# A change to a kernel

A Trainium2 kernel in raw Bass. Each change is traced through the code before it is run; then its result is given, and at the end why.

## The inputs

The reference program's inputs, by name, type and shape:

~~~text
L0_attn_x: float32 [16, 256, 128]
L0_attn_W_qkv: float32 [384, 128]
L0_attn_W_out: float32 [128, 128]
L0_ffn_centroids: float32 [16, 128]
L0_ffn_expert_biases: float32 [16]
L0_ffn_Wr: float32 [16, 128, 128]
L0_ffn_br: float32 [16, 128]
L0_ffn_Ws: float32 [2, 128, 128]
L0_ffn_bs: float32 [2, 128]
L1_attn_ln_gamma: float32 [128]
L1_attn_ln_beta: float32 [128]
L1_attn_w_qkv: float32 [128, 3072]
L1_attn_w_out: float32 [1024, 128]
L1_ffn_w1_w: float32 [512, 128]
L1_ffn_w1_s: float32 [512]
L1_ffn_w2_w: float32 [512, 128]
L1_ffn_w2_s: float32 [512]
L1_ffn_h1_w: float32 [512, 512]
L1_ffn_h1_s: float32 [512]
L1_ffn_h2_w: float32 [512, 512]
L1_ffn_h2_s: float32 [512]
L1_ffn_w3_w: float32 [128, 512]
L1_ffn_w3_s: float32 [128]
~~~

## The kernel

This version passes the check below. Parts that the changes do not touch are left out, as marked.

~~~python
import concourse.bass as bass
from concourse import mybir
from contextlib import ExitStack
def block_kernel(nc, x, w, const, out):
    F32 = mybir.dt.float32
    U32 = mybir.dt.uint32
    ALU = mybir.AluOpType
    ACT = mybir.ActivationFunctionType
    AX = mybir.AxisListType
    P = 128
    SEQS, LEN, E = x.shape
    T = LEN // P
    EPS = 1e-5
    LA_GROUPS, LA_PER_GROUP, LA_D = 4, 4, 8
    LA_HEADS = LA_GROUPS * LA_PER_GROUP
    EXPERTS, PER_BANK = 16, 4
    UNITS_B = T * EXPERTS // PER_BANK
    HEADS, D = 16, 64
    PAIRS = HEADS // 2
    INNER = HEADS * D
    BLK = 512
# ... lines 22 to 27 stand in the diff
        def sb(name, shape, dt=F32):
            return ctx.enter_context(nc.sbuf_tensor(name, shape, dt))
        def sem(name):
            return ctx.enter_context(nc.semaphore(name))
        X = sb("X", [P, SEQS * T, E])
        XnT = sb("XnT", [P, SEQS * LEN])
        U = sb("U", [P, SEQS * T, E])
        xT = sb("xT", [P, 2, LEN])
        stat = sb("stat", [P, T, 6])
# ... lines 37 to 43 stand in the diff
        ident = sb("ident", [P, P])
        tri = sb("tri", [P, P])
        hm = sb("hm", [P, LA_PER_GROUP])
        gm = sb("gm", [P, LA_GROUPS])
        sm = sb("sm", [P, LA_HEADS, LA_D + 1])
        iota = sb("iota", [P, EXPERTS])
        half = sb("half", [2, P])
        rope = sb("rope", [P, T, 2, 2, D])
        la_qkv = sb("la_qkv", [P, 3 * E])
        la_out = sb("la_out", [P, E])
        centT = sb("centT", [P, EXPERTS])
        ebias = sb("ebias", [P, EXPERTS])
        WrT = sb("WrT", [P, EXPERTS * E])
        br = sb("br", [EXPERTS, E])
        WsT = sb("WsT", [P, 2, E])
        Wsh = sb("Wsh", [P, E])
        bs = sb("bs", [2, E])
        gb = sb("gb", [P, 2])
        w_qkv = sb("w_qkv", [P, 3 * INNER])
        w_out = sb("w_out", [P, PAIRS, E])
# ... lines 64 to 67 left out
        w3T = sb("w3T", [P, HID_T, E])
# ... lines 69 to 71 left out
        s3 = sb("s3", [P, E])
        WORK = 2 * (2 * PAIRS * LEN + T * INNER) + 3 * 2 * LEN * 2 + 2 * PAIRS * LEN + 6 * BLK + 8 * HEADS
        work = sb("work", [P, WORK])
        top = [0]
        def carve(*shape):
            n = 1
            for s in shape:
                n *= s
            a = work[:, top[0]:top[0] + n]
            top[0] += n
            assert top[0] <= WORK
            names = "abcde"[:len(shape)]
            if len(shape) > 1:
                a = a.rearrange(f"p ({' '.join(names)}) -> p {' '.join(names)}",
                                **{c: s for c, s in zip(names, shape)})
            return a
        bank = [ctx.enter_context(nc.psum_tensor(f"bank{b}", [P, BLK], F32)) for b in range(8)]
# ... lines 89 to 96 stand in the diff
        x_ready = [sem(f"x_ready{l}") for l in range(LAYERS)]
        a_qk, a_v = sem("a_qk"), sem("a_v")
        y_ready = [sem(f"y_ready{l}") for l in range(LAYERS)]
        n_stats = [sem(f"n_stats{r}") for r in range(5)]
        n_rstd = [sem(f"n_rstd{r}") for r in range(5)]
        n_yn = [sem(f"n_yn{r}") for r in range(5)]
        n_x = [sem(f"n_x{r}") for r in range(5)]
        n_xn = [sem(f"n_xn{r}") for r in range(5)]
        n_u = [sem(f"n_u{r}") for r in range(5)]
        n_tp = [sem(f"n_tp{r}") for r in range(5)]
        n_xnT = [sem(f"n_xnT{r}") for r in range(5)]
        v_chain = [sem(f"v_chain{r}") for r in range(5)]
        p_chain = [sem(f"p_chain{r}") for r in range(5)]
        def reached(count):
            return max(count, 0) if isinstance(count, int) else count
        def at_most_all(count):
            return min(count, SEQS) if isinstance(count, int) else count
        def wait_apart(eng, s, value, held, held_value):
            if not isinstance(value, int):
                eng.lower_val(value)
            eng.wait_ge(held, held_value)
            eng.wait_ge(s, value)
        def i_is(i, *ns):
            return isinstance(i, int) and i in ns
        class Chain:
            def __init__(self, eng, s, per_step):
                self.eng, self.s, self.n = eng, s, per_step
            def begin(self, i):
                self.i, self.k = i, 0
            def mark(self, ins):
                ins.then_inc(self.s, 1)
                self.k += 1
# ... lines 129 to 135 stand in the diff
            for i in range(peeled):
                step(i, i % 2)
            with eng.Fori(peeled // 2, SEQS // 2 - 1) as j:
                for p in range(2):
# ... lines 140 to 149 stand in the diff
            return (buf[:, bass.ds(i * T + t, 1), :] if not isinstance(i, int)
                    else buf[:, i * T + t:i * T + t + 1, :])
        def seq_cols(buf, i):
            return buf[:, bass.ds(i * LEN, LEN)] if not isinstance(i, int) else buf[:, i * LEN:(i + 1) * LEN]
        POST = [0, 1, 1, 1, 1]
        PRE = [1, 1, 2, 1, 0]
        ROUNDS = [a + b for a, b in zip(POST, PRE)]
        def norm_vector(dve, r, ch, y_of, y_count=1):
            def stats(i, k, src):
                for t in range(T):
                    ch.mark(nc.vector.bn_stats(stat[:, t, :], src(t)))
                ch.need_apart()
                for t in range(T):
                    ins = nc.vector.bn_aggr(mv[:, t, :], stat[:, t, :])
# ... lines 164 to 167 left out
            def post_apply(i, p):
                dve.wait_ge(n_rstd[r], i * ROUNDS[r] + 1)
                dve.wait_ge(n_x[r], reached(i))
                for t in range(T):
                    ins = nc.vector.tensor_scalar(yn[:, t, :], y_of(p)[:, t, :], mv[:, t, 0:1],
                                                  rstd[:, t:t + 1], ALU.subtract, ALU.mult)
                ins.then_inc(n_yn[r], 1)
            def pre_stats(k):
                def piece(i, p):
                    if k == 0:
                        if r:
                            dve.wait_ge(n_x[r], i + 1)
                        stats(i, k, lambda t: tile_of(X, i, t).rearrange("p a e -> p (a e)"))
# ... lines 181 to 184 left out
            def pre_apply(k):
                final = k == PRE[r] - 1
                def piece(i, p):
                    dve.wait_ge(n_rstd[r], i * ROUNDS[r] + POST[r] + k + 1)
# ... lines 189 to 192 left out
                    for t in range(T):
                        src = tile_of(X, i, t).rearrange("p a e -> p (a e)") if k == 0 else xa[:, t, :]
                        ins = nc.vector.tensor_scalar((xn if final else xa)[:, t, :], src, mv[:, t, 0:1],
                                                      rstd[:, t:t + 1], ALU.subtract, ALU.mult)
# ... lines 197 to 201 left out
            pieces = [post_stats, post_apply] if POST[r] else []
            for k in range(PRE[r]):
                pieces += [pre_stats(k), pre_apply(k)]
            return pieces
        def norm_marks(r):
            return T * ROUNDS[r] + (T if PRE[r] == 2 else 0)
        def norm_pool(pool, r, i, k):
# ... lines 209 to 215 stand in the diff
                nc.gpsimd.tensor_tensor(xs, xs, yn[:, :, :], ALU.add).then_inc(n_x[r], 1)
# ... lines 217 to 229 stand in the diff
            else:
                ins = nc.scalar.activation(seq_cols(XnT, i), NT, ACT.Copy)
            ins.then_inc(n_xnT[r], 1)
        def layer_begins(eng, l):
            eng.wait_ge(n_xnT[l], SEQS)
            if l == 1:
                eng.wait_ge(n_u[1], SEQS)
        def pool_xT(pool, l, i, p):
            last_use, per_seq = ((a_v, 1), (b_x, UNITS_B), (c_junit, JUNITS), (d_u, 2))[l]
            pool.wait_ge(last_use, reached(per_seq * (i - 1)))
            nc.gpsimd.tensor_copy(xT[:, p, :], seq_cols(XnT, i)).then_inc(x_ready[l], 1)
        top[0] = 0
        VA = LA_D + 1
        neg = carve(BLK)
        ex = carve(BLK)
        qk = carve(2, BLK)
        qblk = carve(2, LA_PER_GROUP, LEN)
        kblk = carve(2, LA_GROUPS, LEN)
# ... lines 248 to 254 left out
        o = carve(T, E)
        oT = carve(LEN)
        QKB, TB, NB = bank[1], bank[2], bank[3]
        KTB = TB[:, 256:256 + P]
        STB = TB[:, 256:256 + LA_HEADS * VA]
        SC = bank[4:8]
        N = NB[:, 0:T * LA_HEADS * VA]
        NH = N.rearrange("p (h c) -> p h c", c=VA)
        a_neg, a_exp, a_feat, a_qb, a_kb, a_va = (
            sem(n) for n in ("a_neg", "a_exp", "a_feat", "a_qb", "a_kb", "a_va"))
        a_s, a_m = sem("a_s"), sem("a_m")
        a_kt, a_ktok, a_sg, a_state = (sem(n) for n in ("a_kt", "a_ktok", "a_sg", "a_state"))
        a_nd, a_den, a_rden, a_o, a_ot, a_oT = (
            sem(n) for n in ("a_nd", "a_den", "a_rden", "a_o", "a_ot", "a_oT"))
        G4 = LA_GROUPS
        UNITS_A = 2 * LA_GROUPS
        def la_qk_tensor(pe, i, p):
            pe.wait_ge(x_ready[LA], i + 1)
            pe.wait_ge(a_feat, reached(i))
            nc.tensor.matmul(QKB[:, 0:LEN], la_qkv[:, 0:E], xT[:, p, :], start=True, stop=True)
            nc.tensor.matmul(QKB[:, LEN:2 * LEN], la_qkv[:, E:2 * E], xT[:, p, :], start=True, stop=True)\
                .then_inc(a_qk, 1)
        def la_v_tensor(pe, i, p):
            pe.wait_ge(x_ready[LA], i + 1)
            pe.wait_ge(a_state, reached(i))
            for t in range(T):
                ins = nc.tensor.matmul(TB[:, t * E:(t + 1) * E], xT[:, p, t * P:(t + 1) * P],
                                       la_qkv[:, 2 * E:3 * E], start=True, stop=True)
            ins.then_inc(a_v, 1)
        def la_feat_vector(dve, i, p, part):
            if part == 0:
# ... lines 286 to 288 left out
            else:
                dve.wait_ge(a_exp, i + 1)
                dve.wait_ge(a_nd, reached(G4 * (i - 1)))
                nc.vector.scalar_tensor_tensor(qk[:, p, :], QKB[:, :], 0.0, ex, ALU.max, ALU.add)\
# ... lines 293 to 303 left out
        def la_blocks_scalar(act, i, p):
# ... lines 305 to 309 left out
            for g in range(LA_GROUPS):
                nc.scalar.activation(kblk[:, p, g, :], qk[:, p, LEN:2 * LEN], ACT.Copy, scale=gm[:, g:g + 1])\
# ... lines 312 to 321 left out
        def la_mask_vector(dve, i, g, t):
            u = 2 * g + t
            tri4 = tri[:, :].rearrange("p (o l) -> p o l", o=1).to_broadcast([P, LA_PER_GROUP, P])
            dve.wait_ge(a_s, UNITS_A * i + u + 1)
            dve.wait_ge(a_nd, reached(G4 * i + g - 1))
            nc.vector.tensor_tensor(at[:, u % 4, :, :], SC[u % 4][:, :].rearrange("p (j l) -> p j l", j=LA_PER_GROUP),
                                    tri4, ALU.mult).then_inc(a_m, 1)
        def la_ktok_tensor(pe, i, p):
            pe.wait_ge(a_va, i + 1)
            pe.wait_ge(a_oT, reached(i - 1))
            pe.wait_ge(a_feat, i + 1)
            nc.tensor.transpose(KTB, qk[:, p, LEN:LEN + P], ident[:, :]).then_inc(a_kt, 1)
        def la_ktok_scalar(act, i):
            act.wait_ge(a_kt, i + 1)
            act.wait_ge(a_sg, reached(i))
            nc.scalar.activation(ktok, KTB, ACT.Copy).then_inc(a_ktok, 1)
# ... lines 338 to 340 left out
        def la_state_vector(dve, i):
            dve.wait_ge(a_sg, i + 1)
            dve.wait_ge(a_nd, reached(G4 * i))
            nc.vector.tensor_tensor(state, STB, sm[:, :, :].rearrange("p h c -> p (h c)"), ALU.mult)\
# ... lines 345 to 361 left out
        def la_divide_vector(dve, i):
# ... lines 363 to 368 left out
            nc.vector.tensor_tensor(
                o.rearrange("p t (h c) -> p (t h) c", c=LA_D), NH[:, :, 0:LA_D],
                rden.rearrange("p (h c) -> p h c", c=1).to_broadcast([P, T * LA_HEADS, LA_D]), ALU.mult)\
                .then_inc(a_o, 1)
        def la_turn_tensor(pe, i):
# ... lines 374 to 379 stand in the diff
        def la_turn_scalar(act, i):
            act.wait_ge(a_ot, i + 1)
            act.wait_ge(y_ready[LA], reached(i))
# ... lines 383 to 392 stand in the diff
        t8 = carve(T, 8)
        ixf = carve(T, 2)
        nm = carve(T)
        ez = carve(T, EXPERTS)
        zs = carve(T)
        e2 = carve(T, 2)
        rz = carve(T)
        g2 = carve(T, 2)
        oh = carve(2, T, EXPERTS)
# ... lines 402 to 407 stand in the diff
        b_z, b_nm, b_e, b_g, b_gt, b_gs, b_sh, b_acc = (
# ... lines 409 to 414 stand in the diff
            for t in range(T):
                ins = nc.tensor.matmul(RB[:, t * EXPERTS:(t + 1) * EXPERTS], xT[:, p, t * P:(t + 1) * P],
                                       centT[:, :], start=True, stop=True)
            ins.then_inc(b_z, 1)
        def moe_gates_tensor(pe, i, p):
            pe.wait_ge(b_g, i + 1)
            for t in range(T):
                ins = nc.tensor.transpose(RB[0:EXPERTS, 256 + t * P:256 + (t + 1) * P], gates[:, p, t, :],
                                          ident[:, :])
            ins.then_inc(b_gt, 1)
        MOE_ROUTER_MARKS = 13
        def moe_router_vector(dve, ch, i, p, part):
            if part == 0:
                dve.wait_ge(b_z, i + 1)
                bias = ebias[:, :].rearrange("p (o e) -> p o e", o=1).to_broadcast([P, T, EXPERTS])
                dve.wait_ge(b_e, reached(i))
                ch.mark(nc.vector.tensor_tensor(zr, RB[:, 0:T * EXPERTS].rearrange("p (t e) -> p t e", t=T),
                                                bias, ALU.add))
                ch.need_apart()
                for t in range(T):
                    ch.mark(nc.vector.max(t8[:, t, :], zr[:, t, :]))
                ch.need_apart()
                nc.vector.tensor_scalar(nm, t8[:, :, 0], -1.0, None, ALU.mult).then_inc(b_nm, 1)
                for t in range(T):
                    ch.mark(nc.vector.max_index(ix8[:, t, :], t8[:, t, :], zr[:, t, :]))
                ch.need()
                ch.mark(nc.vector.tensor_copy(ixf, ix8[:, :, 0:2]))
                return
            dve.wait_ge(b_e, i + 1)
            ch.mark(nc.vector.reciprocal(rz, zs))
            ch.need()
            for t in range(T):
                ch.mark(nc.vector.tensor_scalar(g2[:, t, :], e2[:, t, :], rz[:, t:t + 1], None, ALU.mult))
            ch.need()
            for t in range(T):
                for k in range(2):
                    ch.mark(nc.vector.tensor_scalar(oh[:, k, t, :], iota[:, :], ixf[:, t, k:k + 1],
                                                    g2[:, t, k:k + 1], ALU.is_equal, ALU.mult))
            ch.need()
            dve.wait_ge(b_gt, reached(i - 1))
            nc.vector.tensor_tensor(gates[:, p, :, :], oh[:, 0, :, :], oh[:, 1, :, :], ALU.add).then_inc(b_g, 1)
# ... lines 456 to 464 left out
        def moe_gates_scalar(act, i, p):
            act.wait_ge(b_gt, i + 1)
            act.wait_ge(b_sh, reached(i - 1))
# ... lines 468 to 474 stand in the diff
                nc.tensor.matmul(o, gT[:, p, t * P:(t + 1) * P], br[:, :], start=False, stop=False)
                ins = nc.tensor.matmul(o, half[:, :], bs[:, :], start=False, stop=True)
# ... lines 477 to 484 stand in the diff
        def moe_start_vector(dve, i, p):
            dve.wait_ge(b_sh, i + 1)
            for t in range(T):
                nc.vector.tensor_tensor(acc[:, p, t, :], SHB[:, t * E:(t + 1) * E],
                                        tile_of(U, i, t).rearrange("p a e -> p (a e)"), ALU.add)\
                    .then_inc(b_acc, 1)
        def moe_units_vector(dve, i, p, b, half_):
            if half_ == 0:
                for t in range(T):
                    dve.wait_ge(b_x, i * UNITS_B + b * T + t + 1)
            for k in range(half_ * PER_BANK // 2, (half_ + 1) * PER_BANK // 2):
# ... lines 496 to 508 stand in the diff
        V = carve(2, T, INNER)
        pr = carve(2, T, LEN)
        pn = carve(2, T, LEN)
        pT = carve(2, T, LEN)
        oTs = carve(2, PAIRS, LEN)
        rc = carve(2, BLK)
        rs_ = carve(2, BLK)
        rq = carve(2, BLK)
# ... lines 517 to 519 left out
        SB_, PB, OB, JB = bank[1:3], bank[3:5], bank[5], bank[6:8]
        c_s, c_max, c_exp, c_rec, c_pn, c_t, c_pte, c_v, c_oe = (
            sem(n) for n in ("c_s", "c_max", "c_exp", "c_rec", "c_pn", "c_t", "c_pte", "c_v", "c_oe"))
        c_junit = sem("c_junit")
        c_jv = sem("c_jv")
        c_js = sem("c_js")
        c_mul = sem("c_mul")
        c_rope = sem("c_rope")
# ... lines 528 to 535 left out
        place = {u: k for k, u in enumerate(order)}
# ... lines 537 to 540 left out
        def sa_unit_tensor(pe, i, p, unit):
# ... lines 542 to 548 left out
            if kind == "turn":
                pe.wait_ge(c_rope, i * ROPES + 4 * t + b + 1)
                for q in range(4):
                    ins = nc.tensor.transpose(bank_[:, q * P:(q + 1) * P], rq[:, b % 2, q * P:(q + 1) * P],
                                              ident[:, :])
            else:
                if k == 0:
                    pe.wait_ge(x_ready[SA], i + 1)
                ins = nc.tensor.matmul(bank_[:, :], xT[:, p, t * P:(t + 1) * P], w_qkv[:, b * BLK:(b + 1) * BLK],
                                       start=True, stop=True)
            ins.then_inc(c_junit, 1)
        def sa_unit_vector(dve, i, p, unit):
# ... lines 561 to 571 left out
            dst = [a[:, b % 2, :].rearrange("p (h s d) -> p h s d", s=2, d=D // 2) for a in (rc, rs_)]
            nc.vector.tensor_tensor(dst[0], src, table(0), ALU.mult)
            nc.vector.tensor_tensor(dst[1], src[:, :, ::-1, :], table(1), ALU.mult).then_inc(c_jv, 1)
        def sa_unit_pool(pool, i, p, unit):
# ... lines 576 to 581 left out
            back = 0 if b >= 2 or t > 0 else 1
            pool.wait_ge(c_junit, reached((i - back) * JUNITS + place[before] + 1))
            nc.gpsimd.tensor_tensor(rq[:, b % 2, :], rc[:, b % 2, :], rs_[:, b % 2, :], ALU.add)\
                .then_inc(c_rope, 1)
        def sa_unit_scalar(act, i, p, unit):
# ... lines 587 to 592 left out
            if kind == "v":
                dst = V[:, p, t, (b - 4) * BLK:(b - 3) * BLK]
                src = bank_[:, :]
            else:
                dst = (QT if b < 2 else KT)[:, p, 4 * (b % 2):4 * (b % 2) + 4, t * P:(t + 1) * P]
                src = bank_[:, :].rearrange("p (q l) -> p q l", q=4)
            nc.scalar.activation(dst, src, ACT.Copy).then_inc(c_js, 1)
# ... lines 600 to 609 left out
        def sa_max_vector(dve, i, h):
# ... lines 611 to 614 left out
            nc.vector.tensor_reduce(nmax[:, h, :], SB_[h % 2][:, :].rearrange("p (t k) -> p t k", t=T),
                                    AX.X, ALU.max, negate=True).then_inc(c_max, 1)
# ... lines 617 to 659 left out
        def sa_pv_scalar(act, i, p, h):
            act.wait_ge(c_v, i * HEADS + h + 1)
            act.wait_ge(y_ready[SA], reached(i - 1))
            nc.scalar.activation(oTs[:, p, h // 2, :], OB[:, 0:LEN], ACT.Copy).then_inc(c_oe, 1)
        def sa_out_tensor(pe, i, p):
            pe.wait_ge(c_oe, (i + 1) * PAIRS)
            pe.wait_ge(n_xnT[3], reached(i))
# ... lines 667 to 682 left out
        tg = carve(2, 2, LEN)
        gg = carve(2, 2, LEN)
        hT = carve(2, HID_T, LEN)
        f1 = carve(HID_T, LEN)
        f2 = carve(HID_T, LEN)
        yf = carve(2, T, E)
        GB, UB = (bank[1], bank[3]), (bank[2], bank[4])
        HB = bank[5:7]
        d_g, d_u, d_tanh, d_gg, d_h, d_m1, d_a1, d_m2, d_a2, d_y = (
            sem(n) for n in ("d_g", "d_u", "d_tanh", "d_gg", "d_h", "d_m1", "d_a1", "d_m2", "d_a2", "d_y"))
        def ffn_in_tensor(pe, i, p):
            pe.wait_ge(x_ready[FFN], i + 1)
            for m in range(2):
                for banks, wT, done, empty in ((GB, w1T, d_g, d_gg), (UB, w2T, d_u, d_h)):
                    pe.wait_ge(empty, reached(2 * (i - 1) + m + 1))
                    for k in range(2):
                        ob = 2 * m + k
                        ins = nc.tensor.matmul(banks[m][:, k * LEN:(k + 1) * LEN], wT[:, ob * P:(ob + 1) * P],
                                               xT[:, p, :], start=True, stop=True)
                    ins.then_inc(done, 1)
        def ffn_in_scalar(act, i):
            for m in range(2):
                act.wait_ge(d_g, 2 * i + m + 1)
                act.wait_ge(d_gg, reached(2 * (i - 1) + m + 1))
                for k in range(2):
                    ob = 2 * m + k
                    ins = nc.scalar.activation(tg[:, m, k, :], GB[m][:, k * LEN:(k + 1) * LEN], ACT.Tanh,
                                               scale=s1h[:, ob:ob + 1])
                ins.then_inc(d_tanh, 1)
        def ffn_in_vector(dve, i, p):
            for m in range(2):
                dve.wait_ge(d_tanh, 2 * i + m + 1)
                dve.wait_ge(d_h, reached(2 * (i - 1) + m + 1))
                nc.vector.scalar_tensor_tensor(gg[:, m, :, :].rearrange("p k l -> p (k l)"),
                                               tg[:, m, :, :].rearrange("p k l -> p (k l)"), 1.0, GB[m][:, :],
                                               ALU.add, ALU.mult).then_inc(d_gg, 1)
# ... lines 719 to 722 left out
                for k in range(2):
                    ob = 2 * m + k
                    ins = nc.vector.scalar_tensor_tensor(hT[:, p, ob, :], UB[m][:, k * LEN:(k + 1) * LEN],
                                                         s12[:, ob:ob + 1], gg[:, m, k, :], ALU.mult, ALU.mult)
                ins.then_inc(d_h, 1)
        def ffn_product(pe, src, wT, written, emptied, base):
            for m in range(2):
                pe.wait_ge(emptied, reached(base + m + 1))
                for k in range(2):
                    ob = 2 * m + k
                    for kb in range(HID_T):
                        ins = nc.tensor.matmul(HB[m][:, k * LEN:(k + 1) * LEN],
                                               wT[:, kb, ob * P:(ob + 1) * P], src[:, kb, :],
                                               start=(kb == 0), stop=(kb == HID_T - 1))
                ins.then_inc(written, 1)
        block = ctx.enter_context(nc.Block())
        @block.sync
# ... lines 740 to 753 stand in the diff
                sp.dma_start(dst, src).then_inc(s_w[MOE], 16)
            for dst, src in ((gb[:, 0:1], w["L1_attn_ln_gamma"]), (gb[:, 1:2], w["L1_attn_ln_beta"]),
                             (w_qkv[:, :], w["L1_attn_w_qkv"]),
                             (w_out[:, :, :], w["L1_attn_w_out"].rearrange("(q p) e -> p q e", p=P))):
                sp.dma_start(dst, src).then_inc(s_w[SA], 16)
            for dst, src in ((w1T[:, :], w["L1_ffn_w1_w"]), (w2T[:, :], w["L1_ffn_w2_w"]),
# ... lines 760 to 763 left out
                             (s3[:, :], w["L1_ffn_w3_s"].to_broadcast([P, E]))):
                sp.dma_start(dst, src).then_inc(s_w[FFN], 16)
            with sp.Fori(0, SEQS) as i:
                sp.wait_ge(n_x[4], i + 1)
                sp.dma_start(ov[:, bass.ds(i * T, T), :], X[:, bass.ds(i * T, T), :]).then_inc(s_out, 16)
            sp.wait_ge(s_out, 16 * SEQS)
        @block.gpsimd
# ... lines 771 to 783 stand in the diff
                    norm_pool(pool, 1, i - LA_LAG, 1)
            over_sequences(pool, la_step, 4)
            for i in range(SEQS - LA_LAG, SEQS):
                for k in range(ROUNDS[1]):
                    norm_pool(pool, 1, i, k)
            layer_begins(pool, MOE)
            pool_xT(pool, MOE, 0, 0)
# ... lines 791 to 796 stand in the diff
            over_sequences(pool, moe_step)
            for k in range(ROUNDS[2]):
                norm_pool(pool, 2, SEQS - 1, k)
# ... lines 800 to 803 left out
            def sa_step(i, p):
                more = not (i_is(i, SEQS - 1))
                if more:
                    pool_xT(pool, SA, i + 1, 1 - p)
                for h in range(HEADS):
                    if more:
                        for u in slots[h]:
                            sa_unit_pool(pool, i + 1, 1 - p, u)
                    if h in SA_ROUND_SLOTS and not (i_is(i, 0)):
                        norm_pool(pool, 3, i - 1, SA_ROUND_SLOTS.index(h))
            over_sequences(pool, sa_step)
            for k in range(ROUNDS[3]):
                norm_pool(pool, 3, SEQS - 1, k)
            layer_begins(pool, FFN)
            pool_xT(pool, FFN, 0, 0)
            def ffn_step(i, p):
                if not (i_is(i, SEQS - 1)):
                    pool_xT(pool, FFN, i + 1, 1 - p)
                if not (i_is(i, 0)):
                    norm_pool(pool, 4, i - 1, 0)
            over_sequences(pool, ffn_step)
            norm_pool(pool, 4, SEQS - 1, 0)
        @block.vector
        def _(dve):
            chains = [Chain(dve, v_chain[r], n) for r, n in enumerate(
                (norm_marks(0), norm_marks(1), norm_marks(2), norm_marks(3), norm_marks(4)))]
            def run_piece(r, pieces, k, i, p):
                ch = chains[r]
                if k == 0:
                    ch.begin(i)
                pieces[k](i, p)
# ... lines 835 to 844 stand in the diff
            def la_step(i, p):
                more, live = not i_is(i, SEQS - 1, SEQS), not i_is(i, SEQS)
                for g in range(LA_GROUPS):
# ... lines 848 to 853 left out
                    if g == 1 and more:
                        la_feat_vector(dve, i + 1, 1 - p, 0)
                    if not i_is(i, 0, 1):
                        run_piece(1, n1, g, i - LA_LAG, p)
                    if live:
                        la_mask_vector(dve, i, g, 1)
                    if g == 2 and more:
# ... lines 861 to 863 left out
            for k in range(len(n1)):
                run_piece(1, n1, k, SEQS - 1, 1)
            layer_begins(dve, MOE)
            dve.wait_ge(s_w[MOE], 16 * 6)
            nc.vector.tensor_tensor(Wsh[:, :], WsT[:, 0, :], WsT[:, 1, :], ALU.add).then_inc(s_wsh, 1)
            dve.wait_ge(s_wsh, 1)
            nc.vector.tensor_scalar(Wsh[:, :], Wsh[:, :], 0.5, None, ALU.mult).then_inc(s_wsh, 1)
            rch = Chain(dve, b_rch, MOE_ROUTER_MARKS)
            rch.begin(0)
# ... lines 873 to 889 stand in the diff
            layer_begins(dve, SA)
            for u in order:
                sa_unit_vector(dve, 0, 0, u)
            n3 = norm_vector(dve, 3, chains[3], lambda p: Yt)
# ... lines 894 to 899 left out
            def sa_step(i, p):
                for h in range(HEADS):
# ... lines 902 to 905 left out
                    if h in SA_PIECE_SLOTS and not i_is(i, 0):
                        run_piece(3, n3, SA_PIECE_SLOTS.index(h), i - 1, 1 - p)
# ... lines 908 to 910 left out
            for k in range(len(n3)):
                run_piece(3, n3, k, SEQS - 1, 1)
            layer_begins(dve, FFN)
            dve.wait_ge(s_w[FFN], 16 * 7)
            nc.vector.tensor_scalar(s1h[:, :], fs[:, 0, :], 0.5, None, ALU.mult).then_inc(s_fs, 1)
            dve.wait_ge(s_fs, 1)
            nc.vector.tensor_tensor(s12[:, :], s1h[:, :], fs[:, 1, :], ALU.mult).then_inc(s_fs, 1)
            dve.wait_ge(s_fs, 2)
            ffn_in_vector(dve, 0, 0)
            n4 = norm_vector(dve, 4, chains[4], lambda p: yf[:, p, :, :])
            def ffn_step(i, p):
                if not (i_is(i, 0)):
                    for k in range(len(n4)):
                        run_piece(4, n4, k, i - 1, 1 - p)
# ... lines 925 to 927 left out
                nc.vector.tensor_tensor(
                    yf[:, p, :, :], Yt,
                    s3[:, :].rearrange("p (o e) -> p o e", o=1).to_broadcast([P, T, E]), ALU.mult)\
                    .then_inc(y_ready[FFN], 1)
            over_sequences(dve, ffn_step)
            for k in range(len(n4)):
# ... lines 934 to 940 stand in the diff
            la_blocks_scalar(act, 0, 0)
            la_ktok_scalar(act, 0)
            def la_step(i, p):
                more = not i_is(i, SEQS - 1, SEQS)
                if more:
                    la_exp_scalar(act, i + 1)
                    la_v_scalar(act, i + 1, 1 - p)
                if not i_is(i, 0):
# ... lines 949 to 965 stand in the diff
                    norm_scalar(act, 2, i - 2)
                if not i_is(i, SEQS - 1, SEQS):
                    moe_gates_scalar(act, i + 1, 1 - p)
            over_sequences(act, moe_step, 4)
            moe_step(SEQS, 0)
            norm_scalar(act, 2, SEQS - 1)
# ... lines 972 to 986 left out
            def sa_step(i, p):
                for h in range(HEADS):
                    sa_slot(i, p, h)
                    if h == SA_NORM_SLOT and not i_is(i, 0):
                        norm_scalar(act, 3, i - 1)
# ... lines 992 to 994 left out
            norm_scalar(act, 3, SEQS - 1)
# ... lines 996 to 998 left out
            def gelu(i, product, dst, written, done):
                for m in range(2):
                    act.wait_ge(written, 2 * i + m + 1)
                    for k in range(2):
                        ob = 2 * m + k
                        ins = nc.scalar.activation(dst[:, ob, :], HB[m][:, k * LEN:(k + 1) * LEN], ACT.Gelu,
                                                   scale=fs[:, 2 + product, ob:ob + 1])
# ... lines 1006 to 1010 left out
                    ffn_in_scalar(act, i + 1)
                act.wait_ge(d_y, reached(i))
                gelu(i, 1, f2, d_m2, d_a2)
# ... lines 1014 to 1021 stand in the diff
            la_ktok_tensor(pe, 0, 0)
            def la_step(i, p):
                more, live = not i_is(i, SEQS - 1, SEQS), not i_is(i, SEQS)
                for g in range(LA_GROUPS):
# ... lines 1026 to 1033 left out
                        la_sums_tensor(pe, i, p, g - 1)
                    if g == 0 and not i_is(i, 0):
                        la_sums_tensor(pe, i - 1, 1 - p, LA_GROUPS - 1)
                    if g == 0 and more:
# ... lines 1038 to 1052 stand in the diff
            moe_router_tensor(pe, 0, 0)
            moe_gates_tensor(pe, 0, 0)
            moe_shared_tensor(pe, 0, 0)
            def moe_step(i, p):
                more = not i_is(i, SEQS - 1)
                for u in range(UNITS_B):
                    moe_unit_tensor(pe, i, p, u)
                    if u == 3 and more:
                        moe_router_tensor(pe, i + 1, 1 - p)
                    if u == 5 and not i_is(i, 0, 1):
                        norm_tensor(pe, 2, i - 2)
                if more:
# ... lines 1065 to 1067 left out
            norm_tensor(pe, 2, SEQS - 2)
            norm_tensor(pe, 2, SEQS - 1)
# ... lines 1070 to 1087 left out
            def sa_step(i, p):
                for h in range(HEADS):
                    sa_slot(i, p, h)
                    if h == SA_NORM_SLOT and not i_is(i, 0):
                        norm_tensor(pe, 3, i - 1)
# ... lines 1093 to 1095 left out
            norm_tensor(pe, 3, SEQS - 1)
# ... lines 1097 to 1152 left out
    both = np.stack([cs * f(64 ** -0.5), cs], 1)
    c["rope"] = both.reshape(2, 128, 2, 2, 64).transpose(1, 0, 2, 3, 4)
    return c
def kernel(**inputs):
# ... lines 1157 to 1170 left out
    const = {n: given(n, a) for n, a in _constants(np).items()}
# ... lines 1172 to 1176 left out
~~~

## The check

Each version is built for the chip and then run in the instruction-level simulator with its race detector on. The run must end, and the outputs must be finite and agree with the reference within bounds. A version can fail by a data race, a semaphore race, a deadlock, NaN or inf, wrong values, a read of memory that it has not written, or a refusal by the build. The simulator fills memory that was never written with NaN and refuses most reads of bytes that still belong to an earlier tile.

## Change 1, to the kernel above

~~~diff
--- before.py
+++ after.py
@@ -22,6 +22,8 @@
     BLOCKS = 3 * INNER // BLK
     HID_T = 512 // P
     LAYERS = 4
+    CHUNKS = 4
+    CHUNK = SEQS * T // CHUNKS
     LA, MOE, SA, FFN = range(LAYERS)
     ctx = ExitStack()
     with ctx:
@@ -37,7 +39,7 @@
         mv = sb("mv", [P, T, 2])
         ve = sb("ve", [P, T])
         rstd = sb("rstd", [P, T])
-        nhalf = sb("nhalf", [P, T])
+        nhalf = sb("nhalf", [P, CHUNK])
         yn = sb("yn", [P, T, E])
         xa = sb("xa", [P, T, E])
         xn = sb("xn", [P, T, E])
@@ -89,8 +91,8 @@
         Y = bank[0]
         Yt = Y[:, 0:T * E].rearrange("p (t e) -> p t e", t=T)
         NT = Y[:, 256:256 + LEN]
-        s_x = sem("s_x")
-        s_const = sem("s_const")
+        s_x = [sem(f"s_x{c}") for c in range(CHUNKS)]
+        s_ident, s_const = sem("s_ident"), sem("s_const")
         s_w = [sem(f"s_w{l}") for l in range(LAYERS)]
         s_out = sem("s_out")
         s_nhalf, s_va, s_wsh, s_fs, b_rch = (sem(n) for n in ("s_nhalf", "s_va", "s_wsh", "s_fs", "b_rch"))
@@ -129,7 +131,7 @@
             def need(self, back=0):
                 self.eng.wait_ge(self.s, reached(self.i * self.n + self.k - back))
             def need_apart(self):
-                wait_apart(self.eng, self.s, self.i * self.n + self.k, s_x, 64)
+                wait_apart(self.eng, self.s, self.i * self.n + self.k, s_x[0], 16)
             def end(self):
                 assert self.k == self.n, (self.k, self.n)
         def over_sequences(eng, step, peeled=2):
@@ -140,10 +142,6 @@
                     step(eng.snap(j * 2 + p), p)
             step(SEQS - 2, 0)
             step(SEQS - 1, 1)
-        def over_all(eng, step):
-            step(0)
-            with eng.Fori(1, SEQS) as i:
-                step(i)
         def seq_tiles(buf, i):
             return buf[:, bass.ds(i * T, T), :] if not isinstance(i, int) else buf[:, i * T:(i + 1) * T, :]
         def tile_of(buf, i, t):
@@ -209,7 +207,7 @@
             wait_apart(pool, n_stats[r], i * ROUNDS[r] + k + 1, s_nhalf, 1)
             nc.gpsimd.tensor_scalar(ve[:, :], mv[:, :, 1], EPS, None, ALU.add).then_inc(p_chain[r], 1)
             pool.wait_ge(p_chain[r], i * ROUNDS[r] + k + 1)
-            nc.gpsimd.tensor_tensor(rstd[:, :], ve[:, :], nhalf[:, :], ALU.pow).then_inc(n_rstd[r], 1)
+            nc.gpsimd.tensor_tensor(rstd[:, :], ve[:, :], nhalf[:, 0:T], ALU.pow).then_inc(n_rstd[r], 1)
             if k == 0 and POST[r]:
                 pool.wait_ge(n_yn[r], i + 1)
                 xs = seq_tiles(X, i)
@@ -217,13 +215,13 @@
             if k == ROUNDS[r] - 1 and r == 1:
                 pool.wait_ge(n_xn[r], i + 1)
                 nc.gpsimd.tensor_copy(seq_tiles(U, i), xn[:, :, :]).then_inc(n_u[r], 1)
-        def norm_tensor(pe, r, i):
+        def norm_tensor(pe, r, i, NT=NT):
             pe.wait_ge(n_xn[r], i + 1)
             pe.wait_ge(n_xnT[r], reached(i))
             for t in range(T):
                 ins = nc.tensor.transpose(NT[:, t * P:(t + 1) * P], xn[:, t, :], ident[:, :])
             ins.then_inc(n_tp[r], 1)
-        def norm_scalar(act, r, i):
+        def norm_scalar(act, r, i, NT=NT):
             act.wait_ge(n_tp[r], i + 1)
             if r == 2:
                 ins = nc.scalar.activation(seq_cols(XnT, i), NT, ACT.Identity, bias=gb[:, 1:2], scale=gb[:, 0:1])
@@ -374,6 +372,7 @@
             pe.wait_ge(a_o, i + 1)
             pe.wait_ge(a_state, at_most_all(i + 2))
             pe.wait_ge(a_va, at_most_all(i + 3))
+            pe.wait_ge(n_xnT[1], reached(i - 1))
             for t in range(T):
                 ins = nc.tensor.transpose(TB[:, t * P:(t + 1) * P], o[:, t, :], ident[:, :])
             ins.then_inc(a_ot, 1)
@@ -383,10 +382,59 @@
             nc.scalar.activation(oT, TB[:, 0:LEN], ACT.Copy).then_inc(a_oT, 1)
         def la_out_tensor(pe, i):
             pe.wait_ge(a_oT, i + 1)
-            pe.wait_ge(n_xnT[1], reached(i))
+            pe.wait_ge(n_yn[1], reached(i))
             for t in range(T):
                 ins = nc.tensor.matmul(Yt[:, t, :], oT[:, t * P:(t + 1) * P], la_out[:, :], start=True, stop=True)
             ins.then_inc(y_ready[LA], 1)
+        zstat = carve(2, CHUNK, 6)
+        zmv = carve(2, CHUNK, 2)
+        zve = carve(2, CHUNK)
+        zrstd = carve(2, CHUNK)
+        zxn = carve(2, CHUNK, E)
+        ZB = bank[4:8]
+        z_chain, z_stats, z_ve, z_rstd, z_xn, z_tp, z_xnT = (
+            sem(n) for n in ("z_chain", "z_stats", "z_ve", "z_rstd", "z_xn", "z_tp", "z_xnT"))
+        def first_stats_vector(dve, c):
+            dve.wait_ge(s_x[c], 16)
+            if c >= 2:
+                dve.wait_ge(z_rstd, c - 1)
+            for k in range(CHUNK):
+                nc.vector.bn_stats(zstat[:, c % 2, k, :], X[:, c * CHUNK + k, :]).then_inc(z_chain, 1)
+            dve.wait_ge(z_chain, CHUNK * (c + 1))
+            for k in range(CHUNK):
+                ins = nc.vector.bn_aggr(zmv[:, c % 2, k, :], zstat[:, c % 2, k, :])
+            ins.then_inc(z_stats, 1)
+        def first_apply_vector(dve, c):
+            dve.wait_ge(z_rstd, c + 1)
+            if c >= 2:
+                dve.wait_ge(z_tp, c - 1)
+            for k in range(CHUNK):
+                ins = nc.vector.tensor_scalar(zxn[:, c % 2, k, :], X[:, c * CHUNK + k, :],
+                                              zmv[:, c % 2, k, 0:1], zrstd[:, c % 2, k:k + 1],
+                                              ALU.subtract, ALU.mult)
+            ins.then_inc(z_xn, 1)
+        def first_rstd_pool(pool, c):
+            pool.wait_ge(z_stats, c + 1)
+            nc.gpsimd.tensor_scalar(zve[:, c % 2, :], zmv[:, c % 2, :, 1], EPS, None, ALU.add).then_inc(z_ve, 1)
+            pool.wait_ge(z_ve, c + 1)
+            if c >= 2:
+                pool.wait_ge(z_xn, c - 1)
+            nc.gpsimd.tensor_tensor(zrstd[:, c % 2, :], zve[:, c % 2, :], nhalf[:, :], ALU.pow)\
+                .then_inc(z_rstd, 1)
+        def first_turn_tensor(pe, c):
+            pe.wait_ge(z_xn, c + 1)
+            if c >= 2:
+                pe.wait_ge(z_xnT, c - 1)
+            for k in range(CHUNK):
+                ins = nc.tensor.transpose(ZB[2 * (c % 2) + k // 4][:, k % 4 * P:(k % 4 + 1) * P],
+                                          zxn[:, c % 2, k, :], ident[:, :])
+            ins.then_inc(z_tp, 1)
+        def first_turn_scalar(act, c):
+            act.wait_ge(z_tp, c + 1)
+            for k in range(2):
+                ins = nc.scalar.activation(XnT[:, (2 * c + k) * BLK:(2 * c + k + 1) * BLK],
+                                           ZB[2 * (c % 2) + k][:, :], ACT.Copy)
+            ins.then_inc(z_xnT, 1)
         LA_LAG = 2
         top[0] = 0
         zr = carve(T, EXPERTS)
@@ -402,6 +450,8 @@
         gates = carve(2, T, EXPERTS)
         gT = carve(2, LEN)[0:EXPERTS, :, :]
         acc = carve(2, T, E)
+        tmp = carve(T, PER_BANK, E)
+        tsum = carve(T, E)
         ix8 = sb("ix8", [P, T, 8], U32)
         RB, SHB = bank[1], bank[2]
         XB = bank[3:7]
@@ -409,6 +459,10 @@
             sem(n) for n in ("b_z", "b_nm", "b_e", "b_g", "b_gt", "b_gs", "b_sh", "b_acc"))
         y_ready[MOE] = b_acc
         b_x = sem("b_x")
+        b_tmp, b_pair, b_tsum = sem("b_tmp"), sem("b_pair"), sem("b_tsum")
+        ACCS = 1 + EXPERTS - PER_BANK + 1
+        def added(i, e, t):
+            return (i * ACCS + 1 + e - PER_BANK) * T + t + 1
         def moe_router_tensor(pe, i, p):
             pe.wait_ge(x_ready[MOE], i + 1)
             pe.wait_ge(b_gs, reached(i))
@@ -468,7 +522,7 @@
             nc.scalar.activation(gT[:, p, :], RB[0:EXPERTS, 256:256 + LEN], ACT.Copy).then_inc(b_gs, 1)
         def moe_shared_tensor(pe, i, p):
             pe.wait_ge(b_gs, i + 1)
-            pe.wait_ge(b_acc, reached(i * T * (EXPERTS + 1) - T * EXPERTS))
+            pe.wait_ge(b_acc, reached((i - 1) * T * ACCS + T))
             for t in range(T):
                 o = SHB[:, t * E:(t + 1) * E]
                 nc.tensor.matmul(o, xT[:, p, t * P:(t + 1) * P], Wsh[:, :], start=True, stop=False)
@@ -477,8 +531,11 @@
             ins.then_inc(b_sh, 1)
         def moe_unit_tensor(pe, i, p, u):
             t, b = u % T, u // T
-            back, e = (0, (b - 1) * PER_BANK - 1) if b >= 2 else (1, (b + 3) * PER_BANK - 1)
-            pe.wait_ge(b_acc, reached((i - back) * T * (EXPERTS + 1) + T * (e + 1) + t + 1))
+            if b == 2:
+                pe.wait_ge(b_tmp, 2 * i + t + 1)
+            else:
+                block, back = ((2, 1), (3, 1), None, (1, 0))[b]
+                pe.wait_ge(b_acc, reached(added(i - back, (block + 1) * PER_BANK - 1, t)))
             ins = nc.tensor.matmul(XB[u % 4][:, :], xT[:, p, t * P:(t + 1) * P], WrT[:, b * BLK:(b + 1) * BLK],
                                    start=True, stop=True)
             ins.then_inc(b_x, 1)
@@ -496,13 +553,33 @@
                 e = b * PER_BANK + k
                 for t in range(T):
                     u = b * T + t
-                    dve.wait_ge(b_acc, reached(i * T * (EXPERTS + 1) + T * (e + 1) + t - 1))
+                    dve.wait_ge(b_acc, reached(added(i, e - 1, t)))
                     ins = nc.vector.scalar_tensor_tensor(
                         acc[:, p, t, :], XB[u % 4][:, k * E:(k + 1) * E], gates[:, p, t, e:e + 1],
                         acc[:, p, t, :], ALU.mult, ALU.add)
                     ins.then_inc(b_acc, 1)
-        MOE_SLOTS = (("norm", 0), ("router", 0), ("norm", 1), ("router", 1),
-                     ("norm", 2), ("norm", 3), ("norm", 4), ("norm", 5))
+        def moe_block_scalar(act, i, p):
+            for t in range(T):
+                act.wait_ge(b_x, i * UNITS_B + t + 1)
+                if t == 0:
+                    act.wait_ge(b_tsum, reached(i))
+                for e in range(PER_BANK):
+                    ins = nc.scalar.activation(tmp[:, t, e, :], XB[t][:, e * E:(e + 1) * E], ACT.Copy,
+                                               scale=gates[:, p, t, e:e + 1])
+                ins.then_inc(b_tmp, 1)
+        def moe_block_pool(pool, i):
+            pool.wait_ge(b_tmp, 2 * i + 2)
+            nc.gpsimd.tensor_tensor(tmp[:, :, 0:2, :], tmp[:, :, 0:2, :], tmp[:, :, 2:4, :], ALU.add)\
+                .then_inc(b_pair, 1)
+            pool.wait_ge(b_pair, i + 1)
+            pool.wait_ge(b_acc, reached(i * T * ACCS))
+            nc.gpsimd.tensor_tensor(tsum, tmp[:, :, 0, :], tmp[:, :, 1, :], ALU.add).then_inc(b_tsum, 1)
+        def moe_end_vector(dve, i, p):
+            dve.wait_ge(b_tsum, i + 1)
+            dve.wait_ge(b_acc, (i + 1) * T * ACCS - T)
+            nc.vector.tensor_tensor(acc[:, p, :, :], acc[:, p, :, :], tsum, ALU.add).then_inc(b_acc, T)
+        MOE_SLOTS = ((("norm", 0),), (("router", 0), ("norm", 1)), (("norm", 2),), (("router", 1), ("norm", 3)),
+                     (("norm", 4),), (("norm", 5),))
         top[0] = 0
         QT = carve(2, PAIRS, LEN)
         KT = carve(2, PAIRS, LEN)
@@ -740,14 +817,16 @@
         def _(sp):
             xv = x.rearrange("b (t p) e -> p (b t) e", p=P)
             ov = out.rearrange("b (t p) e -> p (b t) e", p=P)
-            sp.dma_start(X[:, 0:8, :], xv[:, 0:8, :]).then_inc(s_x, 16)
-            for name, dst in (("ident", ident), ("tri", tri), ("hm", hm), ("gm", gm), ("sm", sm), ("iota", iota),
+            for c in range(CHUNKS):
+                part = slice(c * CHUNK, (c + 1) * CHUNK)
+                sp.dma_start(X[:, part, :], xv[:, part, :]).then_inc(s_x[c], 16)
+                if c == 0:
+                    sp.dma_start(ident[:, :], const["ident"]).then_inc(s_ident, 16)
+            for name, dst in (("tri", tri), ("hm", hm), ("gm", gm), ("sm", sm), ("iota", iota),
                               ("half", half), ("rope", rope)):
                 sp.dma_start(dst[:], const[name]).then_inc(s_const, 16)
             sp.dma_start(la_qkv[:, :], w["L0_attn_W_qkv"]).then_inc(s_w[LA], 16)
             sp.dma_start(la_out[:, :], w["L0_attn_W_out"]).then_inc(s_w[LA], 16)
-            for c in range(1, 4):
-                sp.dma_start(X[:, 8 * c:8 * c + 8, :], xv[:, 8 * c:8 * c + 8, :]).then_inc(s_x, 16)
             for dst, src in ((centT[:, :], w["L0_ffn_centroids"]), (WrT[:, :], w["L0_ffn_Wr"]),
                              (br[:, :], w["L0_ffn_br"]), (WsT[:, :, :], w["L0_ffn_Ws"]), (bs[:, :], w["L0_ffn_bs"]),
                              (ebias[:, :], w["L0_ffn_expert_biases"].to_broadcast([P, EXPERTS]))):
@@ -771,13 +850,16 @@
         def _(pool):
             nc.gpsimd.memset(nhalf[:, :], -0.5).then_inc(s_nhalf, 1)
             pool.wait_ge(s_nhalf, 1)
-            over_all(pool, lambda i: norm_pool(pool, 0, i, 0))
-            pool.wait_ge(n_xnT[0], SEQS)
+            for c in range(CHUNKS):
+                first_rstd_pool(pool, c)
+            pool.wait_ge(z_xnT, 1)
             pool_xT(pool, LA, 0, 0)
             pool_xT(pool, LA, 1, 1)
             def la_step(i, p):
                 if not i_is(i, 0, 1):
                     norm_pool(pool, 1, i - LA_LAG, 0)
+                if i_is(i, 0):
+                    pool.wait_ge(z_xnT, CHUNKS)
                 if not i_is(i, SEQS - 2, SEQS - 1):
                     pool_xT(pool, LA, i + 2, p)
                 if not i_is(i, 0, 1):
@@ -791,6 +873,7 @@
             def moe_step(i, p):
                 if not (i_is(i, SEQS - 1)):
                     pool_xT(pool, MOE, i + 1, 1 - p)
+                moe_block_pool(pool, i)
                 if not (i_is(i, 0)):
                     for k in range(ROUNDS[2]):
                         norm_pool(pool, 2, i - 1, k)
@@ -835,10 +918,12 @@
                 if k == len(pieces) - 1:
                     ch.end()
             nc.vector.memset(va_all, 1.0).then_inc(s_va, 1)
-            pieces = norm_vector(dve, 0, chains[0], None)
-            dve.wait_ge(s_x, 64)
-            over_all(dve, lambda i: [run_piece(0, pieces, k, i, 0) for k in range(len(pieces))])
-            dve.wait_ge(s_const, 16 * 8)
+            first_stats_vector(dve, 0)
+            for c in range(CHUNKS):
+                if c < CHUNKS - 1:
+                    first_stats_vector(dve, c + 1)
+                first_apply_vector(dve, c)
+            dve.wait_ge(s_const, 16 * 7)
             for part in range(2):
                 la_feat_vector(dve, 0, 0, part)
             n1 = norm_vector(dve, 1, chains[1], lambda p: Yt)
@@ -873,17 +958,19 @@
             for part in range(2):
                 moe_router_vector(dve, rch, 0, 0, part)
             rch.end()
-            n2 = norm_vector(dve, 2, chains[2], lambda p: acc[:, p, :, :], T * (EXPERTS + 1))
+            n2 = norm_vector(dve, 2, chains[2], lambda p: acc[:, p, :, :], T * ACCS)
             def moe_step(i, p):
                 moe_start_vector(dve, i, p)
-                for slot, (what, part) in enumerate(MOE_SLOTS):
-                    moe_units_vector(dve, i, p, slot // 2, slot % 2)
-                    if what == "norm" and not i_is(i, 0):
-                        run_piece(2, n2, part, i - 1, 1 - p)
-                    if what == "router" and not i_is(i, SEQS - 1):
-                        if part == 0:
-                            rch.begin(i + 1)
-                        moe_router_vector(dve, rch, i + 1, 1 - p, part)
+                for slot, works in enumerate(MOE_SLOTS):
+                    moe_units_vector(dve, i, p, 1 + slot // 2, slot % 2)
+                    for what, part in works:
+                        if what == "norm" and not i_is(i, 0):
+                            run_piece(2, n2, part, i - 1, 1 - p)
+                        if what == "router" and not i_is(i, SEQS - 1):
+                            if part == 0:
+                                rch.begin(i + 1)
+                            moe_router_vector(dve, rch, i + 1, 1 - p, part)
+                moe_end_vector(dve, i, p)
             over_sequences(dve, moe_step)
             for k in range(len(n2)):
                 run_piece(2, n2, k, SEQS - 1, 1)
@@ -934,7 +1021,8 @@
                 run_piece(4, n4, k, SEQS - 1, 1)
         @block.scalar
         def _(act):
-            over_all(act, lambda i: norm_scalar(act, 0, i))
+            for c in range(CHUNKS):
+                first_turn_scalar(act, c)
             act.wait_ge(s_va, 1)
             la_exp_scalar(act, 0)
             la_v_scalar(act, 0, 0)
@@ -949,17 +1037,20 @@
                     la_turn_scalar(act, i - 1)
                 if more:
                     la_blocks_scalar(act, i + 1, 1 - p)
+                if not i_is(i, 0, 1):
+                    norm_scalar(act, 1, i - LA_LAG, TB[:, 0:LEN])
+                if more:
                     la_ktok_scalar(act, i + 1)
-                if not i_is(i, 0, 1):
-                    norm_scalar(act, 1, i - LA_LAG)
             over_sequences(act, la_step, 4)
             la_step(SEQS, 0)
-            norm_scalar(act, 1, SEQS - 1)
+            norm_scalar(act, 1, SEQS - 1, TB[:, 0:LEN])
             layer_begins(act, MOE)
             act.wait_ge(s_w[SA], 16 * 4)
             moe_router_scalar(act, 0, 0)
             moe_gates_scalar(act, 0, 0)
             def moe_step(i, p):
+                if not i_is(i, SEQS):
+                    moe_block_scalar(act, i, p)
                 if not i_is(i, SEQS - 1, SEQS):
                     moe_router_scalar(act, i + 1, 1 - p)
                 if not i_is(i, 0, 1):
@@ -1014,8 +1105,10 @@
             over_sequences(act, ffn_step)
         @block.tensor
         def _(pe):
-            pe.wait_ge(s_const, 16 * 8)
-            over_all(pe, lambda i: norm_tensor(pe, 0, i))
+            pe.wait_ge(s_ident, 16)
+            for c in range(CHUNKS):
+                first_turn_tensor(pe, c)
+            pe.wait_ge(z_xnT, CHUNKS)
             pe.wait_ge(s_w[LA], 32)
             la_qk_tensor(pe, 0, 0)
             la_v_tensor(pe, 0, 0)
@@ -1038,15 +1131,16 @@
                         la_qk_tensor(pe, i + 1, 1 - p)
                     if g == 1 and more:
                         la_v_tensor(pe, i + 1, 1 - p)
-                    if g == 3 and more:
-                        la_ktok_tensor(pe, i + 1, 1 - p)
-                if not i_is(i, 0, 1):
-                    norm_tensor(pe, 1, i - LA_LAG)
                 if not i_is(i, 0):
                     la_out_tensor(pe, i - 1)
+                if more:
+                    la_ktok_tensor(pe, i + 1, 1 - p)
+                if not i_is(i, 0, 1):
+                    pe.wait_ge(a_oT, reached(i - 1))
+                    norm_tensor(pe, 1, i - LA_LAG, TB)
             over_sequences(pe, la_step, 4)
             la_step(SEQS, 0)
-            norm_tensor(pe, 1, SEQS - 1)
+            norm_tensor(pe, 1, SEQS - 1, TB)
             layer_begins(pe, MOE)
             pe.wait_ge(s_w[MOE], 16 * 6)
             pe.wait_ge(s_wsh, 2)
~~~

### Trace

1. The diff in order.
   - `CHUNKS`/`CHUNK`: X has 32 tiles (SEQS=16, T=2), so CHUNK=8.
   - `nhalf` widens to 8 columns. `s_x` becomes four semaphores; `s_ident` is new.
   - `need_apart` holds on `s_x[0]`, and `over_all` goes.
   - `norm_tensor`/`norm_scalar` take `NT`.
   - `la_turn_tensor` waits on `n_xnT[1]`; `la_out_tensor` waits on `n_yn[1]`.
   - New `first_*` helpers use the `z*` carves, banks 4..7 and seven semaphores.
   - MoE block 0 moves to scalar and pool through `tmp`/`tsum`. `b_acc` is recounted with ACCS=14, and `MOE_SLOTS` is regrouped.
   - DMAs are reordered, and `s_const` totals 7*16.
   - Round 1 transposes go into TB. On scalar `norm_scalar` now precedes `la_ktok_scalar`; on tensor, out, ktok and norm follow the g loop.

2. Space. The z carves take 96+32+16+16+2048 = 2208 words after the LA carves. WORK = 12288+3072+4096+3072+128 = 22656 words, guarded by an assert. The MoE carves reach about 2500 words. Named SBUF grows 24 bytes per partition. Nothing presses.

3. Are the chunk loads complete before being read? `s_x[c]` has one DMA each and `dve.wait_ge(s_x[c], 16)` takes the full count, so two DMAs never share a chunk's count. `ident` has its own semaphore. Seven names remain on `s_const`, matching `16 * 7`. Tensor no longer waits for `half`, and scalar reads `hm`/`gm`; is that ordered? Vector waits 112 before its first `la_feat_vector`, and scalar's blocks and tensor's ktok follow `a_feat`. MoE follows `n_xnT[1]`, downstream of that. Ordered.

4. First norm, buffers of parity 0. Vector order: stats 0, stats 1, apply 0, stats 2, apply 1, stats 3, apply 2, apply 3.
   - Stats 2 waits `z_rstd` >= 1, so the pool has read zmv 0. Aggr 2 overwrites zmv 0 after apply 0 read it; the wait `z_chain` >= 24 sits between, and the vector queue is FIFO.
   - The bn_stats to bn_aggr read-after-write has waits 8, 16, 24, 32.
   - Pool pow 2 waits `z_xn` >= 1 before replacing zrstd 0. zve 2 follows `z_stats` >= 3, which followed `z_rstd` >= 1.
   - Apply 2 waits `z_tp` >= 1 for zxn 0.
   - Tensor chunk 2 waits `z_xnT` >= 1 for banks 4 and 5; chunk 3 waits 2 for banks 6 and 7.
   
   No cycle: stats 2 needs only pool chunk 0.

5. Chunk c holds tiles 8c..8c+7, columns 1024c onward; scalar writes `(2*c+k)*512`. Every one of the 4096 columns is written. Pool copies sequences 0 and 1 after `z_xnT` >= 1 (columns 0..511 of 1024), and waits for 4 before sequence 2. Tensor waits for 4 before LA, so scores cannot meet scalar's reads of banks 4..7.

6. Who still waits on round 0 semaphores, now never raised? The printed calls of `layer_begins` start at MOE, hence `n_xnT[1]`. The pool's old wait for `n_xnT[0]` is replaced. Lines 189-192 are left out; the printed code gives no round 0 wait inside rounds 1 to 4.

7. TB now holds V, the o transpose and the round 1 transpose in columns 0..255, with KTB/STB from 256. Take tensor step i=6, norm of sequence 4. `la_ktok_tensor(7)` waited `a_oT` >= 6 and `a_va` >= 8, and turn 5 before it waited `a_state` >= 7. So state 6 has been read by vector and o 5 by scalar. The norm then writes TB. Scalar in step 6 does norm 4 first and ktok 7 second, so it reads no KTB while tensor writes the norm.

8. Does step 7 overwrite norm 4 in TB too soon? `la_v_tensor(8)` has no `n_xnT[1]` wait. It waits `a_state` >= 8, state of sequence 7, whose state product depends on ktok 7. Scalar issued ktok 7 after norm 4, and its queue is strict FIFO. The moved scalar lines supply the order. The state product's line is left out, but the `a_ktok`, `a_sg`, `a_state` naming and the state use of ktok give the chain. Turn 6 also waits `n_xnT[1]` >= 5, which is norm 4.

9. The ends. Step 15 has no ktok; turn 14 waits `a_state` >= 16, out 14 waits `a_oT` >= 15, then norm 13. Step 16: turn 15, out 15, norm 14. The final norm 15 waits `n_xnT[1]` >= 15.

10. Bank 0: `la_out_tensor(i)` rewrites Yt after `n_yn[1]` >= i, so apply i-1 has read it. NT in bank 0 is unused by round 1, so scalar no longer touches that bank. Can out 5 in step 6 deadlock? It needs apply 4, vector piece 1 at g=1, which needs y 4 from step 5 and the pool's first round. All precede. Norm 4 then needs vector g=3, whose masks need only scores and sums issued in the loop.

11. MoE counts. `added(i,e,t)` = (14i+e-3)*2+t+1. Sequence 0: start raises to 2; e=4 waits 1 and 2 and raises to 4; e=15 ends at 26. `moe_end_vector` waits 28-2 = 26 and adds 2, making 28. The norm's y_count is 28. Shared i+1 waits 28i+2, the starts of i.

12. Banks XB. Units 4,5 reuse XB[0], XB[1] after `b_tmp` >= 2i+1, 2i+2. Units 0,1 wait for e=11 of i-1, units 2,3 for e=15 of i-1, units 6,7 for e=7 of i. Each waits for the true last reader.

13. tmp, tsum, gates. Scalar block i waits `b_tsum` >= i, so both pool adds of i-1 are done. The pool's second add waits `b_pair`, and `b_acc` >= 28i ensures end i-1 read tsum. Gates for i+1 overwrite those of i-1, read by scalar; vector has passed end i-1, hence `b_tsum` >= i. Scalar's read of new gates follows its `b_gt` wait.

14. MoE deadlock, step i: scalar block i needs units 0 and 1. Pool block i precedes its norm rounds, so vector's norm pieces and end are fed. Router scalar i+1 needs vector part 0 after block 1. Unit 5 then norm i-2 is ready. Gates i+1 come after part 1. No cycle.

15. Operand legality. The pool touches only SBUF (`tmp`, `tsum`, `zmv`, `nhalf`). Scalar reads PSUM with a per-partition scale. `moe_end_vector` has SBUF inputs on all partitions, so start quadrants agree. One doubt: `.then_inc(b_acc, T)` adds 2 from a compute instruction, while the Trainium skill's overview says compute semaphores increment by 1. It does not describe a refusal, and every consumer waits either at or below 28i+26 or for 28i+28, so no value in between matters. This stays a small risk.

16. Weighing: no uncovered access found. The riskiest new one is the round 1 transpose in TB ahead of the next V product; it is closed by `norm_scalar(act, 1, i - LA_LAG, TB[:, 0:LEN])` standing before `la_ktok_scalar`. Residual doubts are the increment of 2 and the omitted lines. The forecast is a pass.

Verdict before the run: it passes the check (chance of passing: 85 in 100).

### Result

The version passed the check.

## Why change 1 passed

A near version failed with a data race:

~~~text
PsumBankConflict: PSUM bank conflict (core 0): PE WRITE(bank2) and the earlier Activation READ(bank2) both use PSUM bank 2, partitions 0-31, and nothing orders them: the earlier instruction is Activation instruction #213 and engine PE is only synchronized with Activation instructions through #212.
Prior Instruction I-4562 : ACT Activation wait:S[n_tp1]>=14 out=[dt.float32@XnT_set+3328:[[4096, 128], [1, 256]]] in=[dt.float32@bank2_set:[[512, 128], [1, 256]], 0, 1, 0] func=ActivationFunctionType.Copy  update:S[n_xnT1]++1
[cut]
~~~

From that version to this one:

~~~diff
--- before.py
+++ after.py
@@ -373,4 +373,5 @@
             pe.wait_ge(a_state, at_most_all(i + 2))
             pe.wait_ge(a_va, at_most_all(i + 3))
+            pe.wait_ge(n_xnT[1], reached(i - 1))
             for t in range(T):
                 ins = nc.tensor.transpose(TB[:, t * P:(t + 1) * P], o[:, t, :], ident[:, :])
~~~

The change moves the round 1 transpose from `NT` in bank 0 to `TB`, which is `bank[2]` and also takes the o transpose. `la_turn_tensor` must therefore not write `TB` while scalar still copies an earlier norm out of it.

In middle steps the chain through `la_ktok_scalar` orders this: scalar issues `norm_scalar` first, and `la_turn_tensor` waits `a_state`. Step 15 has no ktok, so nothing follows norm 13 on that chain. The waits of turn 15 are capped by `at_most_all` at `a_state` >= 16 and `a_va` >= 16, and both can be met before norm 13 is copied.

The added `pe.wait_ge(n_xnT[1], reached(i - 1))` asks for 14 at turn 15, exactly the count that norm 13 raises.

The near version lacks only that line. Its message shows the scalar read waiting `n_tp1` >= 14 and writing `XnT_set+3328`, which is 13*256, so it is norm 13. The PE instruction is cut; likely it is turn 15. PE is synchronized only through #212, while the read is #213.

The deciding rule, that two engines need an order on one PSUM bank and quadrant, comes from the message and from the Trainium skill's PSUM page. In the kernel before the change the norm transpose sat in bank 0, so turn 15 never met it.

The trace in hindsight. The forecast was right. Steps 7 and 8 carried it: they traced the reuse of `TB` and noted that turn 6 waits `n_xnT[1]` >= 5. 

The tail was only partly closed. Step 9 lists "turn 15, out 15, norm 14" without asking what orders turn 15 after the copy of norm 13. Step 16 credits the order of scalar's calls, which covers middle steps but not this one.

Step 8 rested on the left-out state product line, and step 6 on left-out lines 189-192. The pass settles both for the simulator, and also the doubt over `.then_inc(b_acc, T)`; none was run on a chip.

To carry over. When a transpose moves into a PSUM bank shared with other stages, check each writer of that bank in the last steps too, where conditional work is skipped and capped waits such as `at_most_all` no longer imply that the newest reader has finished.
